# A change to a kernel

A Trainium2 kernel in raw Bass. Each change is traced through the code before it is run; then its result is given, and at the end why.

## The inputs

From the reference program:

~~~python
kernel_name = 'mk_perceiver_d1_seqx_r8_3b9205'
~~~

The reference program's inputs, by name, type and shape:

~~~text
x: float32 [32, 64, 512]
ctx_4096: float32 [32, 128, 512]
L0_xattn_Wq_d: float32 [512, 64]
L0_xattn_W_qk: float32 [64, 512]
L0_xattn_Wkv_d: float32 [512, 32]
L0_xattn_Wv_u: float32 [32, 512]
L0_attn_Wqkv: float32 [512, 384]
L0_attn_bqkv: float32 [384]
L0_attn_Wo: float32 [128, 512]
L0_attn_bo: float32 [512]
L0_ffn_weight: float32 [512, 512]
L0_ffn_hadamard: float32 [512, 512]
~~~

## The kernel

This version passes the check below. Parts that the changes do not touch are left out, as marked.

~~~python
from contextlib import ExitStack
import numpy as np
import concourse.bass as bass
from concourse import mybir
F32 = mybir.dt.float32
BF16 = mybir.dt.bfloat16
ALU = mybir.AluOpType
ACT = mybir.ActivationFunctionType
AX = mybir.AxisListType
P = 128
B, SQ, SKV, E = 32, 64, 128, 512
PAIRS = B // 2
EC = E // P
NH, LAT = 16, 32
LQ = E // 8
D2 = E // 4
EPS = 1e-5
ROUND = 1.5 * 2.0 ** 23
QMAX, QMIN, FLOOR = 7.0, -8.0, 1e-5
FIRST, LAST = 4, 12
END = PAIRS - 1
def perceiver_kernel(nc, x_rows, x_cols, ctx_cols, wq_d, w_qk, wkv_d, wv_u, wqkv, bqkv, wo, bo, weight, hadamard, out):
    with ExitStack() as ctx:
        def sb(name, shape, dt=F32):
            return ctx.enter_context(nc.sbuf_tensor(name, shape, dt))
        def sem(name):
            return ctx.enter_context(nc.semaphore(name))
# ... lines 28 to 44 left out
        tern_t = sb("tern_t", [P, EC, E], BF16)
# ... lines 46 to 50 left out
        scale_row = sb("scale_row", [P, E])
        ident = sb("ident", [P, P])
        ident_b = sb("ident_b", [P, P], BF16)
# ... lines 54 to 57 left out
        round_c = sb("round_c", [P, 1])
# ... lines 59 to 93 left out
        rsum2 = sb("rsum2", [P, 1])
        p2t = sb("p2t", [P, P])
        o2t = sb("o2t", [P, P])
        x3 = sb("x3", [P, 2, E])
        stat3 = sb("stat3", [P, 6])
        mv3 = sb("mv3", [P, 2])
# ... lines 100 to 104 left out
        step_raw = sb("step_raw", [P, 1])
        qinv = sb("qinv", [P, 1])
        qscale = sb("qscale", [P, 1])
        z = sb("z", [P, E])
        qi = sb("qi", [P, E], BF16)
        qi_t = sb("qi_t", [P, EC, P], BF16)
        prod = sb("prod", [P, E])
        res = sb("res", [P, 2, E])
        ps = ctx.enter_context(nc.psum_tensor("ps", [P, 8, 512], F32))
        B1, B2, B3, B4 = 4, 5, 6, 7
        def b2(n):
            return {END: 0, END - 1: 2}.get(n, B2)
        def b3(n):
            return 1 if n == END else B3
        qit_bank = ps[:, B1, :].bitcast(BF16)[:, 0:E]
        ld_w = {k: sem("ld_" + k) for k in ("wq", "wkv", "wqk", "wv", "wqkv", "b", "wo", "w", "had")}
        ld_xt = [sem(f"ld_xt{i}") for i in range(2)]
        ld_ct = [sem(f"ld_ct{i}") for i in range(2)]
        ld_xs = [sem(f"ld_xs{i}") for i in range(2)]
        ld_xr = [sem(f"ld_xr{i}") for i in range(2)]
        res_free = [sem(f"res_free{i}") for i in range(2)]
        (consts_set, ident_set, zero_wv, mean_made, wq_ready, wabs_done, wscale_done, whalf_done, neg_done,
         tern_done, ternt_made, ternt_read, fold_made, wide_done, row_made, row_read, cb_made, const_ready, bvw_done,
         had_pair, had_added, hmean_made, hmean_read, had_ready) = [sem(n) for n in (
            "consts_set", "ident_set", "zero_wv", "mean_made", "wq_ready", "wabs_done", "wscale_done", "whalf_done",
            "neg_done", "tern_done", "ternt_made", "ternt_read", "fold_made", "wide_done", "row_made", "row_read",
            "cb_made", "const_ready", "bvw_done", "had_pair", "had_added", "hmean_made", "hmean_read",
            "had_ready")]
        made = {k: sem("made_" + k) for k in (
            "lat", "qt", "ckv", "s", "pt", "u", "xo", "x2t", "qk", "v", "s2", "p2t", "o2t", "wo", "x3t", "had", "qit", "int")}
        read = {k: sem("read_" + k) for k in (
            "lat", "qt", "ckv", "u", "xo", "x2t", "qk", "v", "p2t", "o2t", "wo", "x3t", "had", "qit", "int")}
        done = {k: sem("done_" + k) for k in (
            "stat1", "mv1", "aux1", "qk_scale", "mx", "nmx", "exp", "sum", "rsum", "xm", "stat2", "mv2", "aux2", "rstd2",
            "x2n", "x2b", "mx2", "nmx2", "exp2", "rsum2", "stat3", "mv3", "aux3", "rstd3", "floor3", "amax", "step", "qinv",
            "qi", "qscale", "res", "ckv_n")}
        def after(eng, s, n):
            if n >= 0:
                eng.wait_ge(s, n + 1)
        def half_after(eng, s, n, half):
            if n >= 0:
                eng.wait_ge(s, n * 2 + 1 + half)
        def loaded(eng, s, n):
            eng.wait_ge(s[n % 2], (n // 2 + 1) * 16)
        block = ctx.enter_context(nc.Block())
        @block.sync
        def _(sp):
            def load_cols(n):
                after(sp, made["lat"], n - 2)
                sp.dma_start(xt[:, n % 2], x_cols[bass.ds(n, 1)].rearrange("o p c t -> (o p) c t")).then_inc(ld_xt[n % 2], 16)
                sp.dma_start(ct[:, n % 2], ctx_cols[bass.ds(n, 1)].rearrange("o p c t -> (o p) c t")).then_inc(ld_ct[n % 2], 16)
            def load_stat_rows(n):
                after(sp, done["stat1"], n - 2)
                sp.dma_start(xs[:, n % 2], x_rows[bass.ds(n, 1)].rearrange("o p e -> (o p) e")).then_inc(ld_xs[n % 2], 16)
            def load_rows(n):
                after(sp, read["xo"], n - 2)
                sp.dma_start(xr[:, n % 2], x_rows[bass.ds(n, 1)].rearrange("o p e -> (o p) e")).then_inc(ld_xr[n % 2], 16)
            def store(n):
                after(sp, done["res"], n)
                sp.dma_start(out[bass.ds(n, 1)].rearrange("o p e -> (o p) e"), res[:, n % 2]).then_inc(res_free[n % 2], 16)
            sp.dma_start(wq_raw[:], wq_d.rearrange("(c p) n -> p c n", p=P)).then_inc(ld_w["wq"], 16)
            sp.dma_start(wkv_s[:], wkv_d.rearrange("(c p) n -> p c n", p=P)).then_inc(ld_w["wkv"], 16)
            load_cols(0)
            for r in range(2):
                sp.dma_start(wqk2[64 * r:64 * r + 64, :], w_qk).then_inc(ld_w["wqk"], 16)
            load_stat_rows(0)
            load_stat_rows(1)
            load_cols(1)
            for s in range(3):
                sp.dma_start(b_qkv[:, s:s + 1], bqkv.rearrange("(s p o) -> s p o", p=P, o=1)[s]).then_inc(ld_w["b"], 16)
            sp.dma_start(bo_row[:], bo.rearrange("(o n) -> o n", o=1).to_broadcast([P, E])).then_inc(ld_w["b"], 16)
            sp.dma_start(w_rows[:], weight.rearrange("(c p) n -> p c n", p=P)).then_inc(ld_w["w"], 16)
            load_cols(2)
            sp.wait_ge(zero_wv, 1)
            for r in range(4):
                sp.dma_start(wv_bd[32 * r:32 * r + 32, :, 32 * r:32 * r + 32],
                             wv_u.rearrange("l (c r d) -> l c r d", c=EC, r=4)[:, :, r, :]).then_inc(ld_w["wv"], 16)
            load_rows(0)
            load_stat_rows(2)
            sp.dma_start(had_s[:], hadamard.rearrange("(c p) n -> p c n", p=P)).then_inc(ld_w["had"], 16)
            sp.dma_start(wqkv_s[:], wqkv.rearrange("(c p) n -> p c n", p=P)).then_inc(ld_w["wqkv"], 16)
            sp.dma_start(wo_s[:], wo).then_inc(ld_w["wo"], 16)
            load_cols(3)
            load_rows(1)
# ... lines 189 to 198 left out
            load_cols(7)
            load_stat_rows(6)
            def rnd(i):
                load_rows(i + 1)
                load_cols(i + 4)
                load_stat_rows(i + 3)
                store(i - 3)
            for i in range(FIRST, LAST):
                rnd(i)
            load_rows(13)
            load_stat_rows(15)
            store(9)
            load_rows(14)
            store(10)
            load_rows(15)
            for n in range(11, PAIRS):
                store(n)
            for p in range(2):
                sp.wait_ge(res_free[p], 16 * (1 + PAIRS // 2))
        @block.gpsimd
        def _(pool):
            G = nc.gpsimd
            G.memset(mean_w[:], 1.0 / E).then_inc(consts_set, 1)
            G.memset(power[:], -0.5).then_inc(consts_set, 1)
            G.memset(ident[:], 0.0).then_inc(ident_set, 1)
            G.memset(ident_b[:], 0.0).then_inc(ident_set, 1)
            G.memset(p2t[:], 0.0).then_inc(consts_set, 1)
            G.memset(round_c[:], ROUND).then_inc(consts_set, 1)
            pool.wait_ge(ident_set, 2)
            for m in (ident, ident_b):
                G.affine_select(out=m[:], in_=m[:], compare_op=ALU.not_equal, fill=1.0, base=0,
                                pattern=[[-1, P]], channel_multiplier=1).then_inc(ident_set, 1)
            G.memset(wv_bd[:], 0.0).then_inc(zero_wv, 1)
            pool.wait_ge(consts_set, 4)
            for p in range(2):
                G.memset(res[:, p, 0:1], 0.0).then_inc(res_free[p], 16)
            def hadamard_sum():
                pool.wait_ge(ld_w["had"], 16)
                G.tensor_tensor(had_sum[:], had_s[:, 0:2, :], had_s[:, 2:4, :], ALU.add).then_inc(had_pair, 1)
                pool.wait_ge(had_pair, 1)
                G.tensor_tensor(had_mean[:], had_sum[:, 0, :], had_sum[:, 1, :], ALU.add).then_inc(had_added, 1)
            def centred(c):
                pool.wait_ge(hmean_read, 1)
                G.tensor_tensor(had_s[:, c, :], had_s[:, c, :], had_sum[:, 0, :], ALU.subtract).then_inc(had_ready, 1)
            def qks(n):
                after(pool, done["aux1"], n)
                half_after(pool, done["exp"], n - 2, 1)
                G.tensor_tensor(qk_scale[:, n % 2:n % 2 + 1], aux1[:], power[:], ALU.pow).then_inc(done["qk_scale"], 1)
            def rst2(n):
                after(pool, done["aux2"], n)
                after(pool, done["x2n"], n - 1)
                G.tensor_tensor(rstd2[:], aux2[:, 0:1], power[:], ALU.pow).then_inc(done["rstd2"], 1)
            def norm2(n):
                after(pool, made["x2t"], n - 1)
                pool.wait_ge(consts_set, 4)
                after(pool, done["rstd2"], n)
                G.tensor_scalar(x2n[:], x2[:], aux2[:, 1:2], rstd2[:], ALU.add, ALU.mult).then_inc(done["x2n"], 1)
            def rst3(n):
                after(pool, done["qscale"], n - 2)
                after(pool, done["aux3"], n)
                G.tensor_tensor(rstd3[:, n % 2:n % 2 + 1], aux3[:], power[:], ALU.pow).then_inc(done["rstd3"], 1)
            def flo3(n):
                after(pool, done["step"], n - 1)
                pool.wait_ge(consts_set, 4)
                after(pool, done["rstd3"], n)
                G.tensor_scalar(floor3[:], aux3[:], rstd3[:, n % 2:n % 2 + 1], FLOOR, ALU.mult, ALU.mult)\
                    .then_inc(done["floor3"], 1)
            def bias2(n):
                if n == 0:
                    pool.wait_ge(const_ready, 1)
                after(pool, read["xo"], n)
                after(pool, read["wo"], n - 1)
                G.tensor_tensor(x2b[:], x2[:], const_row[:], ALU.add).then_inc(done["x2b"], 1)
            def result(n):
                after(pool, read["int"], n)
                loaded(pool, res_free, n)
                G.tensor_tensor(res[:, n % 2], prod[:], x3[:, n % 2], ALU.add).then_inc(done["res"], 1)
            qks(0); qks(1); hadamard_sum(); qks(2); rst2(0); norm2(0); centred(0); centred(1); centred(2); centred(3)
            bias2(0); qks(3); rst2(1); norm2(1); rst3(0); flo3(0); bias2(1); qks(4); rst2(2); norm2(2); result(0)
            rst3(1); flo3(1); bias2(2); qks(5)
            def rnd(i):
                rst2(i - 1); norm2(i - 1); result(i - 3); rst3(i - 2); flo3(i - 2); bias2(i - 1); qks(i + 2)
# ... lines 281 to 287 left out
        def _(act):
            def copy(dst, src):
                return nc.scalar.activation(dst, src, ACT.Copy)
            def latc(n):
                after(act, made["qt"], n - 1)
                after(act, made["ckv"], n - 1)
                after(act, made["lat"], n)
                copy(lat[:], ps[:, B4, 0:P + 2 * SKV]).then_inc(read["lat"], 1)
            def qtc(n):
                after(act, made["s"], n - 2)
                after(act, made["qt"], n)
                copy(q_t[:, n % 2], ps[:, B3, :].rearrange("p (c b q) -> p b c q", c=EC, b=2)).then_inc(read["qt"], 1)
            def ckc(n):
                after(act, made["s"], n - 2)
                after(act, done["ckv_n"], n - 2)
                after(act, made["ckv"], n)
                copy(ckv[:, n % 2], ps[:, B3, 0:2 * SKV]).then_inc(read["ckv"], 1)
            def exps(n, h0, h1):
                if h0 == 0:
                    half_after(act, made["pt"], n - 1, 0)
                    after(act, done["sum"], n - 1)
                    half_after(act, done["nmx"], n, 0)
                elif h0 == 8:
                    half_after(act, made["pt"], n - 1, 1)
                    after(act, done["rsum"], n - 1)
                    half_after(act, done["nmx"], n, 1)
                for h in range(h0, h1):
                    score, scale = ps[:, h // 4, (h % 4) * P:(h % 4) * P + P], qk_scale[:, n % 2:n % 2 + 1]
                    if h >= 8 and n < END:
                        last = nc.scalar.activation(prob[:, h, :], score, ACT.Exp, bias=nmx[:, h:h + 1], scale=scale,
                                                    accum_out=sum_a[:, h:h + 1])
                    else:
                        last = nc.scalar.activation(prob[:, h, :], score, ACT.Exp, bias=nmx[:, h:h + 1], scale=scale)
                if h1 % 8 == 0:
                    last.then_inc(done["exp"], 1)
            def utc(n):
                after(act, made["xo"], n - 1)
                after(act, made["u"], n)
                copy(u_t[:].rearrange("p c (b q) -> p b c q", b=4),
                     ps[:, 0:4, 0:P].rearrange("p b (c q) -> p b c q", c=EC)).then_inc(read["u"], 1)
            def x2tc(n):
                after(act, made["v"], n - 1)
                after(act, made["x2t"], n)
                copy(x2t[:], ps[:, B3, :].rearrange("p (c t) -> p c t", c=EC)).then_inc(read["x2t"], 1)
            def qkc(n):
                if n == 0:
                    act.wait_ge(ld_w["b"], 64)
                after(act, made["s2"], n - 1)
                after(act, made["qk"], n)
                nc.scalar.activation(q2[:], ps[:, B3, 0:P], ACT.Identity, bias=b_qkv[:, 0:1])
                nc.scalar.activation(k2[:], ps[:, B3, P:2 * P], ACT.Identity, bias=b_qkv[:, 1:2]).then_inc(read["qk"], 1)
            def vc(n):
                after(act, made["o2t"], n - 1)
                after(act, made["v"], n)
                copy(v2[:], ps[:, B1, 0:P]).then_inc(read["v"], 1)
            def exp2(n):
                after(act, done["rsum2"], n - 1)
                after(act, made["p2t"], n - 1)
                after(act, done["nmx2"], n)
                nc.scalar.activation(p2[:], ps[:, b2(n), 0:SQ], ACT.Exp, bias=nmx2[:], scale=float(D2) ** -0.5,
                                     accum_out=sum2[:]).then_inc(done["exp2"], 1)
            def p2tc(n):
                after(act, made["o2t"], n - 1)
                after(act, made["p2t"], n)
                for bb in range(2):
                    h = slice(64 * bb, 64 * bb + 64)
                    last = copy(p2t[h, h], ps[h, B4, h])
                last.then_inc(read["p2t"], 1)
            def o2tc(n):
                after(act, made["wo"], n - 1)
                after(act, made["o2t"], n)
                copy(o2t[:], ps[:, b2(n), 0:P]).then_inc(read["o2t"], 1)
            def x3tc(n):
                after(act, made["had"], n - 1)
                after(act, made["x3t"], n)
                copy(x3t[:], ps[:, b2(n), :].rearrange("p (c t) -> p c t", c=EC)).then_inc(read["x3t"], 1)
            def quant(n):
                act.wait_ge(ld_w["wq"], 16)
                after(act, done["qinv"], n)
                after(act, done["qi"], n - 1)
                nc.scalar.activation(z[:], ps[:, b2(n), :], ACT.Identity, bias=round_c[:], scale=qinv[:])\
                    .then_inc(read["had"], 1)
            def hadamard_mean():
                act.wait_ge(hmean_made, 1)
                copy(had_sum[:, 0, :], ps[:, B1, :]).then_inc(hmean_read, 1)
            def scale_copy():
                act.wait_ge(row_made, 1)
                copy(scale_row[:], ps[:, B2, :]).then_inc(row_read, 1)
            def ternary_copy(half):
                act.wait_ge(ternt_made, 1 + half)
                copy(tern_t[:, 2 * half:2 * half + 2, :], ps[:, (B2, B1)[half], :].bitcast(BF16)
                     .rearrange("p (c o) -> p c o", c=2)).then_inc(ternt_read, 1)
            latc(0); ckc(0); qtc(0); latc(1); ckc(1); exps(0, 0, 8); exps(0, 8, 16); qtc(1); latc(2); utc(0); ckc(2)
            scale_copy(); exps(1, 0, 8); exps(1, 8, 16); qtc(2); latc(3); hadamard_mean(); ternary_copy(0); x2tc(0)
            utc(1); qkc(0); exp2(0); ckc(3); vc(0); p2tc(0); exps(2, 0, 2); o2tc(0); exps(2, 2, 8); exps(2, 8, 10)
            x3tc(0); exps(2, 10, 16); qtc(3); x2tc(1); latc(4); ternary_copy(1); utc(2); quant(0); qkc(1); exp2(1)
            ckc(4); vc(1); p2tc(1); exps(3, 0, 2); o2tc(1); exps(3, 2, 8); exps(3, 8, 10); x3tc(1); exps(3, 10, 16)
            qtc(4); x2tc(2); latc(5); utc(3); quant(1); qkc(2); exp2(2); ckc(5); vc(2); p2tc(2)
            def rnd(i):
                exps(i, 0, 2); o2tc(i - 2); exps(i, 2, 8); exps(i, 8, 10); x3tc(i - 2); exps(i, 10, 16)
                qtc(i + 1); x2tc(i - 1); latc(i + 2); utc(i); quant(i - 2); qkc(i - 1); exp2(i - 1); ckc(i + 2)
                vc(i - 1); p2tc(i - 1)
            for i in range(FIRST, LAST):
                rnd(i)
            exps(12, 0, 2); o2tc(10); exps(12, 2, 4); exps(12, 4, 6); exps(12, 6, 8); exps(12, 8, 10)
            x3tc(10); exps(12, 10, 12); exps(12, 12, 14); exps(12, 14, 16); qtc(13); x2tc(11); latc(14)
            utc(12); quant(10); qkc(11); exp2(11); ckc(14); vc(11); p2tc(11); exps(13, 0, 2); o2tc(11)
            exps(13, 2, 4); exps(13, 4, 6); exps(13, 6, 8); exps(13, 8, 10); x3tc(11); exps(13, 10, 12)
            exps(13, 12, 14); exps(13, 14, 16); qtc(14); x2tc(12); latc(15); utc(13); quant(11); qkc(12)
            exp2(12); ckc(15); vc(12); p2tc(12); exps(14, 0, 2); o2tc(12); exps(14, 2, 4); exps(14, 4, 6)
            exps(14, 6, 8); exps(14, 8, 10); exps(14, 10, 12); x3tc(12); exps(14, 12, 14)
            exps(14, 14, 16); qtc(15); utc(14); x2tc(13); quant(12); qkc(13); exps(15, 0, 2); vc(13)
            exps(15, 2, 4); exp2(13); exps(15, 4, 6); p2tc(13); exps(15, 6, 8); o2tc(13); exps(15, 8, 10)
            exps(15, 10, 12); exps(15, 12, 14); exps(15, 14, 16); x2tc(14); x3tc(13); qkc(14); utc(15)
            exp2(14); p2tc(14); vc(14); o2tc(14); x2tc(15); quant(13); qkc(15); x3tc(14); exp2(15)
            p2tc(15); vc(15); o2tc(15); x3tc(15); quant(14); quant(15)
        @block.vector
        def _(dve):
            V = nc.vector
            dve.wait_ge(mean_made, 1)
            dve.wait_ge(ld_w["wq"], 16)
            V.tensor_tensor(wq_c[:], wq_raw[:], ps[:, B4, 0:LQ].unsqueeze(1).to_broadcast([P, EC, LQ]),
                            ALU.subtract).then_inc(wq_ready, 1)
            dve.wait_ge(ident_set, 4)
            V.tensor_reduce(fold[:], ident[:].rearrange("p (r l) -> p l r", r=4), AX.X, ALU.add).then_inc(fold_made, 1)
            dve.wait_ge(fold_made, 1)
            V.tensor_copy(fold4[:], fold[:].unsqueeze(1).to_broadcast([P, 4, LAT])).then_inc(fold_made, 1)
            def wabs():
                dve.wait_ge(ld_w["w"], 16)
                V.tensor_reduce(w_abs[:], w_rows[:], AX.X, ALU.add, apply_absolute_value=True).then_inc(wabs_done, 1)
            def wscale():
                dve.wait_ge(wabs_done, 1)
                V.tensor_scalar(w_scale[:], w_abs[:], 1.0 / E, FLOOR, ALU.mult, ALU.max).then_inc(wscale_done, 1)
                dve.wait_ge(wscale_done, 1)
                V.tensor_scalar(w_half[:], w_scale[:], 0.5, None, ALU.mult)
                V.tensor_scalar(w_nhalf[:], w_scale[:], -0.5, None, ALU.mult).then_inc(whalf_done, 1)
                V.tensor_copy(w_wide[:], w_scale[:].unsqueeze(2).to_broadcast([P, EC, P])).then_inc(wide_done, 1)
            def ternary(c):
                dve.wait_ge(whalf_done, 1)
                if c:
                    dve.wait_ge(tern_done, c)
                V.tensor_scalar(w_neg[:], w_rows[:, c, :], w_nhalf[:, c:c + 1], None, ALU.is_lt).then_inc(neg_done, 1)
                dve.wait_ge(neg_done, c + 1)
                V.scalar_tensor_tensor(tern[:, c, :], w_rows[:, c, :], w_half[:, c:c + 1], w_neg[:], ALU.is_gt,
                                       ALU.subtract).then_inc(tern_done, 1)
            def wide_v_bias():
                dve.wait_ge(ld_w["b"], 64)
                V.tensor_copy(bv_wide[:], b_qkv[:, 2:3].to_broadcast([P, P])).then_inc(bvw_done, 1)
            def const():
                dve.wait_ge(cb_made, 1)
                V.tensor_tensor(const_row[:], ps[:, B1, :], bo_row[:], ALU.add).then_inc(const_ready, 1)
            def st1(n):
                loaded(dve, ld_xs, n)
                V.bn_stats(stat1[:], xs[:, n % 2]).then_inc(done["stat1"], 1)
                dve.wait_ge(ld_w["wq"], 16)
                after(dve, done["stat1"], n)
                V.bn_aggr(mv1[:], stat1[:]).then_inc(done["mv1"], 1)
                after(dve, done["mv1"], n)
                after(dve, done["qk_scale"], n - 1)
                V.tensor_scalar(aux1[:], mv1[:, 1:2], EPS, float(LAT), ALU.add, ALU.mult).then_inc(done["aux1"], 1)
            def largest(n, half):
                h = slice(8 * half, 8 * half + 8)
                after(dve, made["s"], n)
                V.tensor_reduce(mx[:, h, 0], ps[:, 2 * half:2 * half + 2, :].rearrange("p r (c k) -> p (r c) k", c=EC),
                                AX.X, ALU.max).then_inc(done["mx"], 1)
                after(dve, done["qk_scale"], n)
                half_after(dve, done["mx"], n, half)
                V.tensor_scalar(nmx[:, h], mx[:, h, 0], qk_scale[:, n % 2:n % 2 + 1], -1.0, ALU.mult, ALU.mult)\
                    .then_inc(done["nmx"], 1)
            def ckvT(n):
                after(dve, made["u"], n - 1)
                after(dve, read["ckv"], n)
                V.transpose(ckv_n[:].rearrange("p b c l -> p (b c l)"), ckv[:, n % 2, :]).then_inc(done["ckv_n"], 1)
            def turned(n, half):
                after(dve, made["u"], n - 1)
                half_after(dve, done["exp"], n, half)
                V.transpose(prob_t[:, 2 * half:2 * half + 2, :, :, :].rearrange("p r c b q -> p (r c b q)"),
                            prob[:, 8 * half:8 * half + 8, :].rearrange("p h k -> p (h k)")).then_inc(made["pt"], 1)
            def sums(n):
                half_after(dve, done["exp"], n, 0)
                after(dve, done["rsum"], n - 1)
                V.tensor_reduce(sum_a[:, 0:8], prob[:, 0:8, :], AX.X, ALU.add).then_inc(done["sum"], 1)
            def last_sums():
                half_after(dve, done["exp"], END, 1)
                after(dve, done["rsum"], END - 1)
                V.tensor_reduce(sum_a[:, 8:16], prob[:, 8:16, :], AX.X, ALU.add).then_inc(done["sum"], 1)
            def rsums(n):
                half_after(dve, done["exp"], n, 1)
                after(dve, done["sum"], n + (n == END))
                after(dve, done["xm"], n - 1)
                V.reciprocal(rsum[:], sum_a[:].rearrange("p (r c) -> p c r", r=4)).then_inc(done["rsum"], 1)
            def xmul(n):
                after(dve, made["xo"], n)
                after(dve, done["rsum"], n)
                V.tensor_tensor(xm[:], ps[:, b3(n), :].rearrange("p (h d) -> p h d", h=NH),
                                rsum[:].rearrange("p c (r o) -> p (c r) o", o=1).to_broadcast([P, NH, LAT]), ALU.mult)\
                    .then_inc(done["xm"], 1)
            def xadd(n):
                loaded(dve, ld_xr, n)
                after(dve, done["x2n"], n - 1)
                after(dve, done["x2b"], n - 1)
                after(dve, done["xm"], n)
                V.tensor_tensor(x2[:], xm[:].rearrange("p h d -> p (h d)"), xr[:, n % 2], ALU.add).then_inc(read["xo"], 1)
            def st2(n):
                after(dve, read["xo"], n)
                V.bn_stats(stat2[:], x2[:]).then_inc(done["stat2"], 1)
                dve.wait_ge(ld_w["wq"], 16)
                after(dve, done["stat2"], n)
                V.bn_aggr(mv2[:], stat2[:]).then_inc(done["mv2"], 1)
                after(dve, done["x2n"], n - 1)
                after(dve, done["mv2"], n)
                V.tensor_scalar(aux2[:, 1:2], mv2[:, 0:1], -1.0, None, ALU.mult)
                V.tensor_scalar(aux2[:, 0:1], mv2[:, 1:2], EPS, None, ALU.add).then_inc(done["aux2"], 1)
            def max2(n):
                after(dve, made["s2"], n)
                V.tensor_reduce(mx2[:], ps[:, b2(n), 0:SQ], AX.X, ALU.max).then_inc(done["mx2"], 1)
                after(dve, done["mx2"], n)
                V.tensor_scalar(nmx2[:], mx2[:], -float(D2) ** -0.5, None, ALU.mult).then_inc(done["nmx2"], 1)
            def rsum_2(n):
                after(dve, done["exp2"], n)
                after(dve, read["wo"], n - 1)
                V.reciprocal(rsum2[:], sum2[:]).then_inc(done["rsum2"], 1)
            def x3_(n):
                after(dve, made["wo"], n)
                after(dve, done["rsum2"], n)
                after(dve, done["x2b"], n)
                after(dve, done["res"], n - 2)
                V.scalar_tensor_tensor(x3[:, n % 2], ps[:, b2(n), :], rsum2[:], x2b[:], ALU.mult, ALU.add)\
                    .then_inc(read["wo"], 1)
            def st3(n):
                after(dve, read["wo"], n)
                V.bn_stats(stat3[:], x3[:, n % 2]).then_inc(done["stat3"], 1)
                dve.wait_ge(ld_w["wq"], 16)
                after(dve, done["stat3"], n)
                V.bn_aggr(mv3[:], stat3[:]).then_inc(done["mv3"], 1)
                after(dve, done["mv3"], n)
                after(dve, done["floor3"], n - 1)
                V.tensor_scalar(aux3[:], mv3[:, 1:2], EPS, None, ALU.add).then_inc(done["aux3"], 1)
            def absmax(n):
                after(dve, made["had"], n)
                V.tensor_reduce(amax[:], ps[:, b2(n), :], AX.X, ALU.max, apply_absolute_value=True).then_inc(done["amax"], 1)
            def step(n):
                after(dve, done["amax"], n)
                after(dve, done["floor3"], n)
                after(dve, done["qscale"], n - 1)
                V.tensor_scalar(step_raw[:], amax[:], floor3[:], 1.0 / QMAX, ALU.max, ALU.mult).then_inc(done["step"], 1)
                after(dve, done["step"], n)
                V.reciprocal(qinv[:], step_raw[:]).then_inc(done["qinv"], 1)
            def ints(n):
                after(dve, made["qit"], n - 1)
                after(dve, read["had"], n)
                V.tensor_scalar(qi[:], z[:], ROUND, QMAX, ALU.subtract, ALU.min).then_inc(done["qi"], 1)
            def intsT(n):
                after(dve, made["int"], n - 1)
                after(dve, made["qit"], n)
                V.tensor_scalar(qi_t[:], qit_bank.rearrange("p (c t) -> p c t", c=EC), QMIN, None, ALU.max)\
                    .then_inc(read["qit"], 1)
            def qscales(n):
                after(dve, read["int"], n - 1)
                after(dve, done["rstd3"], n)
                V.tensor_scalar(qscale[:], step_raw[:], rstd3[:, n % 2:n % 2 + 1], None, ALU.mult).then_inc(done["qscale"], 1)
            def last_result():
                after(dve, read["int"], END)
                after(dve, done["res"], END - 1)
                loaded(dve, res_free, END)
                V.tensor_tensor(res[:, END % 2], prod[:], x3[:, END % 2], ALU.add).then_inc(done["res"], 1)
            def product(n):
                if n == 0:
                    dve.wait_ge(row_read, 1)
                after(dve, made["int"], n)
                after(dve, done["qscale"], n)
                after(dve, done["res"], n - 1)
                V.scalar_tensor_tensor(prod[:], ps[:, B1, :], qscale[:], scale_row[:], ALU.mult, ALU.mult)\
                    .then_inc(read["int"], 1)
            st1(0); st1(1); largest(0, 0); largest(0, 1); ckvT(0); wabs(); turned(0, 0); wscale(); ternary(0)
            turned(0, 1); ternary(1); sums(0); rsums(0); ternary(2); largest(1, 0); largest(1, 1); st1(2)
            wide_v_bias(); xmul(0); xadd(0); ckvT(1); st2(0); ternary(3); turned(1, 0); turned(1, 1); sums(1); st1(3)
            const(); rsums(1); max2(0); largest(2, 0); largest(2, 1); rsum_2(0); xmul(1); x3_(0); xadd(1); ckvT(2)
            st2(1); turned(2, 0); turned(2, 1); st3(0); absmax(0); st1(4); step(0); sums(2); ints(0); qscales(0)
            rsums(2); max2(1); largest(3, 0); largest(3, 1); rsum_2(1); xmul(2); x3_(1); intsT(0); xadd(2); ckvT(3)
            st2(2); turned(3, 0); product(0); turned(3, 1); st3(1); absmax(1); st1(5); step(1); sums(3); ints(1)
            qscales(1); rsums(3); max2(2)
            def rnd(i):
                largest(i, 0); largest(i, 1); rsum_2(i - 2); xmul(i - 1); x3_(i - 2); intsT(i - 3); xadd(i - 1)
                ckvT(i); st2(i - 1); turned(i, 0); product(i - 3); turned(i, 1); st3(i - 2); absmax(i - 2)
                st1(i + 2); step(i - 2); sums(i); ints(i - 2); qscales(i - 2); rsums(i); max2(i - 1)
            for i in range(FIRST, LAST):
                rnd(i)
            largest(12, 0); largest(12, 1); rsum_2(10); xmul(11); x3_(10); intsT(9); xadd(11); ckvT(12)
            st2(11); turned(12, 0); product(9); turned(12, 1); st3(10); absmax(10); st1(14); step(10)
            sums(12); ints(10); qscales(10); rsums(12); max2(11); largest(13, 0); largest(13, 1)
            rsum_2(11); xmul(12); x3_(11); intsT(10); xadd(12); ckvT(13); st2(12); turned(13, 0)
            product(10); turned(13, 1); st3(11); absmax(11); st1(15); step(11); sums(13); ints(11)
            qscales(11); rsums(13); max2(12); largest(14, 0); intsT(11); largest(14, 1); ckvT(14)
            rsum_2(12); xmul(13); product(11); xadd(13); x3_(12); turned(14, 0); st3(12); st2(13)
            turned(14, 1); sums(14); ckvT(15); rsums(14); absmax(12); step(12); largest(15, 0)
            largest(15, 1); ints(12); max2(13); xmul(14); xadd(14); qscales(12); st2(14); intsT(12)
            rsum_2(13); x3_(13); turned(15, 0); product(12); turned(15, 1); sums(15); last_sums()
            rsums(15); st3(13); max2(14); xmul(15); xadd(15); st2(15); absmax(13); rsum_2(14); step(13)
            x3_(14); ints(13); st3(14); intsT(13); max2(15); qscales(13); product(13); rsum_2(15)
            x3_(15); absmax(14); step(14); ints(14); qscales(14); st3(15); intsT(14); absmax(15)
            step(15); product(14); ints(15); qscales(15); intsT(15); product(15); last_result()
        @block.tensor
        def _(pe):
            pe.wait_ge(consts_set, 4)
            pe.wait_ge(ld_w["wq"], 16)
            for c in range(EC):
                mm = pe.matmul(ps[:, B4, 0:LQ], mean_w[:], wq_raw[:, c, :], start=(c == 0), stop=(c == EC - 1))
            mm.then_inc(mean_made, 1)
            pe.wait_ge(ident_set, 4)
            pe.wait_ge(wq_ready, 1)
            def wide_bias():
                pe.wait_ge(bvw_done, 1)
                pe.wait_ge(ld_w["wo"], 16)
                pe.wait_ge(hmean_read, 1)
                pe.matmul(ps[:, B1, :], bv_wide[:], wo_s[:], start=True, stop=True).then_inc(cb_made, 1)
            def wide_scale():
                pe.wait_ge(wide_done, 1)
                for o in range(EC):
                    mm = pe.matmul(ps[:, B2, o * P:(o + 1) * P], w_wide[:, o, :], ident[:], start=True, stop=True)
                mm.then_inc(row_made, 1)
            def hadamard_mean():
                pe.wait_ge(had_added, 1)
                pe.matmul(ps[:, B1, :], mean_w[:], had_mean[:], start=True, stop=True).then_inc(hmean_made, 1)
            def ternary_turned(half):
                pe.wait_ge(tern_done, EC)
                if half == 0:
                    pe.wait_ge(row_read, 1)
                else:
                    pe.wait_ge(read["v"], 1)
                for c in range(2):
                    for o in range(EC):
                        col = (EC * c + o) * P
                        mm = pe.transpose(ps[:, (B2, B1)[half], :].bitcast(BF16)[:, col:col + P],
                                          tern[:, o, (2 * half + c) * P:(2 * half + c + 1) * P], ident_b[:])
                mm.then_inc(ternt_made, 1)
            def edge(n, lo, hi=PAIRS):
                return not lo <= n < hi
            def cq(n):
                loaded(pe, ld_xt, n)
                if edge(n, 4):
                    after(pe, read["lat"], n - 1)
                else:
                    after(pe, read["p2t"], n - 4)
                for h in range(2):
                    for t in range(2):
                        c = 2 * t + h
                        pe.matmul(ps[64 * t:64 * t + 64, B4, 0:P], wq_c[:, c, :], xt[:, n % 2, c, :],
                                  start=(h == 0), stop=(h == 1))
            def ckvp(n):
                if n == 0:
                    pe.wait_ge(ld_w["wkv"], 16)
                loaded(pe, ld_ct, n)
                for c in range(EC):
                    mm = pe.matmul(ps[32 * c:32 * c + 32, B4, P:P + 2 * SKV], wkv_s[:, c, :], ct[:, n % 2, c, :],
                                   start=True, stop=True)
                mm.then_inc(made["lat"], 1)
# ... lines 645 to 656 left out
            def foldkv(n):
                if n == 0:
                    pe.wait_ge(fold_made, 2)
                after(pe, read["lat"], n)
                if edge(n, 3):
                    after(pe, read["qt"], n - 1)
                else:
                    after(pe, read["qk"], n - 3)
                pe.matmul(ps[:, B3, 0:2 * SKV], fold4[:].rearrange("p r l -> p (r l)"), lat[:, P:P + 2 * SKV],
                          start=True, stop=True).then_inc(made["ckv"], 1)
            def scores(n):
                after(pe, read["qt"], n)
                after(pe, read["ckv"], n)
                after(pe, read["u"], n - 1)
                for c in range(EC):
                    for r in range(4):
                        g = slice(32 * r, 32 * r + 32)
                        for bb in range(2):
                            mm = pe.matmul(ps[64 * bb:64 * bb + 64, r, c * P:(c + 1) * P], q_t[g, n % 2, bb, c, :],
                                           ckv[g, n % 2, bb * SKV:(bb + 1) * SKV], start=True, stop=True)
                mm.then_inc(made["s"], 1)
            def weighted(n):
                pe.wait_ge(ld_w["wq"], 16)
                half_after(pe, made["pt"], n, 1)
                for kb in range(EC):
                    for b in range(4):
                        g = slice(32 * b, 32 * b + 32)
                        for r in range(4):
                            mm = pe.matmul(ps[32 * r:32 * r + 32, b, 0:P].rearrange("p (c q) -> p c q", c=EC),
                                           ckv_n[g, b // 2, kb, :], prob_t[g, r, :, kb, :],
                                           start=(kb == 0), stop=(kb == EC - 1))
                mm.then_inc(made["u"], 1)
            def xo(n):
                if n == 0:
                    pe.wait_ge(ld_w["wv"], 64)
                after(pe, read["u"], n)
                if edge(n, 0, PAIRS - 2) and n < END:
                    after(pe, read["qk"], n - 1)
                elif n < END:
                    after(pe, read["ckv"], n + 2)
                for c in range(EC):
                    mm = pe.matmul(ps[:, b3(n), c * P:(c + 1) * P], u_t[:, c, :], wv_bd[:, c, :], start=True, stop=True)
                mm.then_inc(made["xo"], 1)
            def x2T(n):
                after(pe, done["x2n"], n)
                if not edge(n, 0, PAIRS - 2):
                    after(pe, read["qt"], n + 2)
                if n == END:
                    after(pe, read["qk"], n - 1)
                for c in range(EC):
                    mm = pe.transpose(ps[:, B3, c * P:(c + 1) * P], x2n[:, c * P:(c + 1) * P], ident[:])
                mm.then_inc(made["x2t"], 1)
            def qk(n):
                if n == 0:
                    pe.wait_ge(ld_w["wqkv"], 16)
                after(pe, read["x2t"], n)
                for s in range(2):
                    for c in range(EC):
                        mm = pe.matmul(ps[:, B3, s * P:(s + 1) * P], wqkv_s[:, c, s * P:(s + 1) * P], x2t[:, c, :],
                                       start=(c == 0), stop=(c == EC - 1))
                mm.then_inc(made["qk"], 1)
            def val(n):
                if n == 0:
                    pe.wait_ge(ld_w["wqkv"], 16)
                    pe.wait_ge(const_ready, 1)
                if n == 1:
                    pe.wait_ge(ternt_read, 2)
                after(pe, read["x2t"], n)
                after(pe, read["int"], n - 2)
                for c in range(EC):
                    mm = pe.matmul(ps[:, B1, 0:P], x2t[:, c, :], wqkv_s[:, c, 2 * P:3 * P], start=(c == 0),
                                   stop=(c == EC - 1))
                mm.then_inc(made["v"], 1)
            def s2(n):
                if n == 0:
                    pe.wait_ge(ternt_read, 1)
                if n >= END - 1:
                    after(pe, read["u"], END)
                else:
                    after(pe, read["had"], n - 1)
                after(pe, read["qk"], n)
                for bb in range(2):
                    h = slice(64 * bb, 64 * bb + 64)
                    mm = pe.matmul(ps[h, b2(n), 0:SQ], q2[:, h], k2[:, h], start=True, stop=True)
                mm.then_inc(made["s2"], 1)
            def p2T(n):
                if edge(n, 0, PAIRS - 3):
                    after(pe, read["p2t"], n - 1)
                else:
                    after(pe, read["lat"], n + 3)
                pe.wait_ge(ld_w["wq"], 16)
                after(pe, done["exp2"], n)
                for bb in range(2):
                    h = slice(64 * bb, 64 * bb + 64)
                    mm = pe.matmul(ps[h, B4, h], p2[h, :], ident[h, h], start=True, stop=True)
                mm.then_inc(made["p2t"], 1)
            def o2(n):
                after(pe, read["v"], n)
                after(pe, read["p2t"], n)
                pe.matmul(ps[:, b2(n), 0:P], v2[:], p2t[:], start=True, stop=True).then_inc(made["o2t"], 1)
            def out2(n):
                after(pe, read["o2t"], n)
                pe.matmul(ps[:, b2(n), :], o2t[:], wo_s[:], start=True, stop=True).then_inc(made["wo"], 1)
            def x3T(n):
                after(pe, read["wo"], n)
                for c in range(EC):
                    mm = pe.transpose(ps[:, b2(n), c * P:(c + 1) * P], x3[:, n % 2, c * P:(c + 1) * P], ident[:])
                mm.then_inc(made["x3t"], 1)
            def had(n, c0=0, c1=EC):
                if n == 0:
                    pe.wait_ge(had_ready, EC)
                after(pe, read["x3t"], n)
                for c in range(c0, c1):
                    mm = pe.matmul(ps[:, b2(n), :], x3t[:, c, :], had_s[:, c, :], start=(c == 0), stop=(c == EC - 1))
                if c1 == EC:
                    mm.then_inc(made["had"], 1)
            def qiT(n):
                if edge(n, 0, PAIRS - 1):
                    after(pe, read["int"], n - 1)
                else:
                    after(pe, read["v"], n + 1)
                after(pe, done["qi"], n)
                for c in range(EC):
                    mm = pe.transpose(qit_bank[:, c * P:(c + 1) * P], qi[:, c * P:(c + 1) * P], ident_b[:])
                mm.then_inc(made["qit"], 1)
            def ternary(n):
                after(pe, read["qit"], n)
                for c in range(EC):
                    mm = pe.matmul(ps[:, B1, :], qi_t[:, c, :], tern_t[:, c, :], start=(c == 0), stop=(c == EC - 1))
                mm.then_inc(made["int"], 1)
            cq(0); ckvp(0); foldkv(0); cq(1); qt(0); ckvp(1); scores(0); foldkv(1); cq(2); qt(1); ckvp(2)
            wide_scale(); weighted(0); scores(1); foldkv(2); xo(0); cq(3); qt(2); ckvp(3); hadamard_mean()
            ternary_turned(0); x2T(0); wide_bias(); weighted(1); qk(0); scores(2); s2(0); foldkv(3); val(0); p2T(0)
            xo(1); o2(0); cq(4); out2(0); qt(3); x3T(0); ckvp(4); ternary_turned(1); had(0); x2T(1); weighted(2)
            qk(1); scores(3); s2(1); foldkv(4); val(1); p2T(1); xo(2); o2(1); cq(5); out2(1); qiT(0); qt(4); x3T(1)
            ckvp(5); ternary(0); had(1); x2T(2); weighted(3); qk(2)
            def rnd(i):
                scores(i); s2(i - 2); foldkv(i + 1); val(i - 2); p2T(i - 2); xo(i - 1); o2(i - 2); cq(i + 2)
                out2(i - 2); qiT(i - 3); qt(i + 1); x3T(i - 2); ckvp(i + 2); ternary(i - 3); had(i - 2); x2T(i - 1)
                weighted(i); qk(i - 1)
            for i in range(FIRST, LAST):
                rnd(i)
            scores(12); s2(10); foldkv(13); val(10); p2T(10); xo(11); o2(10); cq(14); out2(10); qiT(9)
            qt(13); x3T(10); ckvp(14); ternary(9); had(10); x2T(11); weighted(12); qk(11); scores(13)
            s2(11); foldkv(14); val(11); p2T(11); xo(12); o2(11); cq(15); out2(11); qiT(10); qt(14)
            x3T(11); ckvp(15); ternary(10); had(11); x2T(12); weighted(13); qk(12); scores(14); s2(12)
            foldkv(15); val(12); p2T(12); qiT(11); xo(13); o2(12); ternary(11); out2(12); qt(15); x3T(12)
            had(12); weighted(14); x2T(13); scores(15); qk(13); val(13); s2(13); xo(14); p2T(13); o2(13)
            qiT(12); out2(13); ternary(12); x2T(14); x3T(13); qk(14); weighted(15); val(14); s2(14)
            xo(15); had(13, 0, 2); p2T(14); had(13, 2, 3); o2(14); had(13, 3, 4); x2T(15); out2(14)
            qk(15); qiT(13); x3T(14); s2(15); ternary(13); had(14, 0, 1); p2T(15); val(15); had(14, 1, 2)
            o2(15); had(14, 2, 3); out2(15); had(14, 3, 4); x3T(15); had(15, 0, 3); qiT(14)
            had(15, 3, 4); ternary(14); qiT(15); ternary(15)
def kernel(x, ctx_4096, L0_xattn_Wq_d, L0_xattn_W_qk, L0_xattn_Wkv_d, L0_xattn_Wv_u, L0_attn_Wqkv, L0_attn_bqkv,
           L0_attn_Wo, L0_attn_bo, L0_ffn_weight, L0_ffn_hadamard):
    import concourse.bacc as bacc
    from concourse.bass_utils import run_bass_kernel_spmd
    x = np.asarray(x)
    cx = np.asarray(ctx_4096)
    x_rows = np.ascontiguousarray(x.reshape(PAIRS, P, E))
    x_cols = np.ascontiguousarray(x.reshape(PAIRS, P, EC, P).transpose(0, 3, 2, 1))
    ctx_cols = np.ascontiguousarray(cx.reshape(PAIRS, 2 * SKV, EC, P).transpose(0, 3, 2, 1))
    named = [("x_rows", x_rows), ("x_cols", x_cols), ("ctx_cols", ctx_cols), ("wq_d", L0_xattn_Wq_d),
             ("w_qk", L0_xattn_W_qk), ("wkv_d", L0_xattn_Wkv_d), ("wv_u", L0_xattn_Wv_u), ("wqkv", L0_attn_Wqkv),
             ("bqkv", L0_attn_bqkv), ("wo", L0_attn_Wo), ("bo", L0_attn_bo), ("weight", L0_ffn_weight),
             ("hadamard", L0_ffn_hadamard)]
    nc = bacc.Bacc("TRN2", target_bir_lowering=False, num_devices=1)
    arrays, args = {}, []
    for name, a in named:
        a = np.ascontiguousarray(a)
        arrays[name] = a
        args.append(nc.dram_tensor(name, a.shape, mybir.dt.from_np(a.dtype), kind="ExternalInput").ap())
    args.append(nc.dram_tensor("y", (PAIRS, P, E), F32, kind="ExternalOutput").ap())
    perceiver_kernel(nc, *args)
    r = run_bass_kernel_spmd(nc, [arrays], core_ids=[0])
    return r.results[0]["y"].reshape(B, SQ, E)
~~~

## The check

Each version is built for the chip and then run in the instruction-level simulator with its race detector on. The run must end, and the outputs must be finite and agree with the reference within bounds. A version can fail by a data race, a semaphore race, a deadlock, NaN or inf, wrong values, a read of memory that it has not written, or a refusal by the build. The simulator fills memory that was never written with NaN and refuses most reads of bytes that still belong to an earlier tile. The race detector takes semaphore waits and drains, with what follows from them, as order. Queue order serves between TensorE's matmuls and transposes, except in the row-tile case below; on another engine it does not order a compute instruction's write after an earlier compute instruction's read, whatever the distance. It also counts as data races, when nothing orders them, two engines on one PSUM bank and 32-partition quadrant, reads included; two matmuls from different row tiles of one tiling mode into one bank and quadrant; and two Pool instructions in which different Q7 cores both read or both write the same 16 partitions, the cores being counted from each operand's start partition. A wait on an engine's compute instruction covers its earlier compute instructions. Most reads of SBUF or PSUM bytes last written under another tensor's name are refused, padding included.

## Change 1, to the kernel above

~~~diff
--- before.py
+++ after.py
@@ -117,6 +117,7 @@
         def b3(n):
             return 1 if n == END else B3
         qit_bank = ps[:, B1, :].bitcast(BF16)[:, 0:E]
+        last_qit = [ps[:, b, :].bitcast(BF16)[:, 0:2 * P] for b in (B1, B3)]
         ld_w = {k: sem("ld_" + k) for k in ("wq", "wkv", "wqk", "wv", "wqkv", "b", "wo", "w", "had")}
         ld_xt = [sem(f"ld_xt{i}") for i in range(2)]
         ld_ct = [sem(f"ld_ct{i}") for i in range(2)]
@@ -159,6 +160,10 @@
             def load_rows(n):
                 after(sp, read["xo"], n - 2)
                 sp.dma_start(xr[:, n % 2], x_rows[bass.ds(n, 1)].rearrange("o p e -> (o p) e")).then_inc(ld_xr[n % 2], 16)
+            def last_store(half):
+                cols = slice(256 * half, 256 * half + 256)
+                after(sp, done["res"], END + half)
+                sp.dma_start(out[END, :, cols], res[:, END % 2, cols]).then_inc(res_free[END % 2], 16)
             def store(n):
                 after(sp, done["res"], n)
                 sp.dma_start(out[bass.ds(n, 1)].rearrange("o p e -> (o p) e"), res[:, n % 2]).then_inc(res_free[n % 2], 16)
@@ -211,10 +216,12 @@
             load_rows(14)
             store(10)
             load_rows(15)
-            for n in range(11, PAIRS):
+            for n in range(11, END):
                 store(n)
+            last_store(0)
+            last_store(1)
             for p in range(2):
-                sp.wait_ge(res_free[p], 16 * (1 + PAIRS // 2))
+                sp.wait_ge(res_free[p], 16 * (1 + PAIRS // 2 + (p == END % 2)))
         @block.gpsimd
         def _(pool):
             G = nc.gpsimd
@@ -367,6 +374,12 @@
                 after(act, done["qi"], n - 1)
                 nc.scalar.activation(z[:], ps[:, b2(n), :], ACT.Identity, bias=round_c[:], scale=qinv[:])\
                     .then_inc(read["had"], 1)
+            def last_quant(half):
+                cols = slice(256 * half, 256 * half + 256)
+                after(act, done["qinv"], END)
+                after(act, done["qi"], END - 1)
+                nc.scalar.activation(z[:, cols], ps[:, b2(END), cols], ACT.Identity, bias=round_c[:], scale=qinv[:])\
+                    .then_inc(read["had"], 1)
             def hadamard_mean():
                 act.wait_ge(hmean_made, 1)
                 copy(had_sum[:, 0, :], ps[:, B1, :]).then_inc(hmean_read, 1)
@@ -400,7 +413,7 @@
             exps(15, 2, 4); exp2(13); exps(15, 4, 6); p2tc(13); exps(15, 6, 8); o2tc(13); exps(15, 8, 10)
             exps(15, 10, 12); exps(15, 12, 14); exps(15, 14, 16); x2tc(14); x3tc(13); qkc(14); utc(15)
             exp2(14); p2tc(14); vc(14); o2tc(14); x2tc(15); quant(13); qkc(15); x3tc(14); exp2(15)
-            p2tc(15); vc(15); o2tc(15); x3tc(15); quant(14); quant(15)
+            p2tc(15); vc(15); o2tc(15); x3tc(15); quant(14); last_quant(0); last_quant(1)
         @block.vector
         def _(dve):
             V = nc.vector
@@ -537,6 +550,15 @@
                 after(dve, made["qit"], n - 1)
                 after(dve, read["had"], n)
                 V.tensor_scalar(qi[:], z[:], ROUND, QMAX, ALU.subtract, ALU.min).then_inc(done["qi"], 1)
+            def last_ints(half):
+                cols = slice(256 * half, 256 * half + 256)
+                after(dve, made["qit"], END - 1)
+                after(dve, read["had"], END + half)
+                V.tensor_scalar(qi[:, cols], z[:, cols], ROUND, QMAX, ALU.subtract, ALU.min).then_inc(done["qi"], 1)
+            def last_intsT(half):
+                after(dve, made["int"], END - 1)
+                after(dve, made["qit"], END + half)
+                V.tensor_scalar(qi_t[:, 2 * half:2 * half + 2, :], last_qit[half].rearrange("p (c t) -> p c t", c=2), QMIN, None, ALU.max).then_inc(read["qit"], 1)
             def intsT(n):
                 after(dve, made["int"], n - 1)
                 after(dve, made["qit"], n)
@@ -546,11 +568,16 @@
                 after(dve, read["int"], n - 1)
                 after(dve, done["rstd3"], n)
                 V.tensor_scalar(qscale[:], step_raw[:], rstd3[:, n % 2:n % 2 + 1], None, ALU.mult).then_inc(done["qscale"], 1)
-            def last_result():
-                after(dve, read["int"], END)
+            def last_product(half):
+                cols = slice(256 * half, 256 * half + 256)
+                after(dve, made["int"], END + half)
+                after(dve, done["qscale"], END)
                 after(dve, done["res"], END - 1)
+                V.scalar_tensor_tensor(prod[:, cols], ps[:, (B1, B4)[half], cols], qscale[:], scale_row[:, cols], ALU.mult, ALU.mult)\
+                    .then_inc(read["int"], 1)
                 loaded(dve, res_free, END)
-                V.tensor_tensor(res[:, END % 2], prod[:], x3[:, END % 2], ALU.add).then_inc(done["res"], 1)
+                after(dve, read["int"], END + half)
+                V.tensor_tensor(res[:, END % 2, cols], prod[:, cols], x3[:, END % 2, cols], ALU.add).then_inc(done["res"], 1)
             def product(n):
                 if n == 0:
                     dve.wait_ge(row_read, 1)
@@ -586,7 +613,8 @@
             rsums(15); st3(13); max2(14); xmul(15); xadd(15); st2(15); absmax(13); rsum_2(14); step(13)
             x3_(14); ints(13); st3(14); intsT(13); max2(15); qscales(13); product(13); rsum_2(15)
             x3_(15); absmax(14); step(14); ints(14); qscales(14); st3(15); intsT(14); absmax(15)
-            step(15); product(14); ints(15); qscales(15); intsT(15); product(15); last_result()
+            step(15); product(14); last_ints(0); last_ints(1); qscales(15)
+            last_intsT(0); last_intsT(1); last_product(0); last_product(1)
         @block.tensor
         def _(pe):
             pe.wait_ge(consts_set, 4)
@@ -779,6 +807,22 @@
                 for c in range(EC):
                     mm = pe.transpose(qit_bank[:, c * P:(c + 1) * P], qi[:, c * P:(c + 1) * P], ident_b[:])
                 mm.then_inc(made["qit"], 1)
+            def last_qiT(half):
+                after(pe, read["int"], END - 1)
+                after(pe, read["qk"], END)
+                after(pe, done["qi"], END + half)
+                for c in range(2 * half, 2 * half + 2):
+                    mm = pe.transpose(last_qit[half][:, (c - 2 * half) * P:(c - 2 * half + 1) * P],
+                                      qi[:, c * P:(c + 1) * P], ident_b[:])
+                mm.then_inc(made["qit"], 1)
+            def last_ternary(half):
+                cols = slice(256 * half, 256 * half + 256)
+                after(pe, read["p2t"], END)
+                after(pe, read["qit"], END + 1)
+                for c in range(EC):
+                    mm = pe.matmul(ps[:, (B1, B4)[half], cols], qi_t[:, c, :], tern_t[:, c, cols], start=(c == 0),
+                                   stop=(c == EC - 1))
+                mm.then_inc(made["int"], 1)
             def ternary(n):
                 after(pe, read["qit"], n)
                 for c in range(EC):
@@ -806,7 +850,8 @@
             xo(15); had(13, 0, 2); p2T(14); had(13, 2, 3); o2(14); had(13, 3, 4); x2T(15); out2(14)
             qk(15); qiT(13); x3T(14); s2(15); ternary(13); had(14, 0, 1); p2T(15); val(15); had(14, 1, 2)
             o2(15); had(14, 2, 3); out2(15); had(14, 3, 4); x3T(15); had(15, 0, 3); qiT(14)
-            had(15, 3, 4); ternary(14); qiT(15); ternary(15)
+            had(15, 3, 4); ternary(14); last_qiT(0); last_qiT(1)
+            last_ternary(0); last_ternary(1)
 def kernel(x, ctx_4096, L0_xattn_Wq_d, L0_xattn_W_qk, L0_xattn_Wkv_d, L0_xattn_Wv_u, L0_attn_Wqkv, L0_attn_bqkv,
            L0_attn_Wo, L0_attn_bo, L0_ffn_weight, L0_ffn_hadamard):
     import concourse.bacc as bacc
~~~

### Trace

1. The hunks, in order.
- `last_qit`: bf16 views of 256 elements (512 bytes) at the start of banks B1 = 4 and B3 = 6.
- `last_store(half)`: waits on `done["res"]`, stores 256 columns of `res[:, 1]`, adds 16 to `res_free[1]`.
- SP tail: `store` runs over 11..14, then two half stores. The final wait on `res_free[1]` rises from 144 to 160.
- `last_quant(half)`: ACT, bank 0 columns to `z` columns, increments `read["had"]`. It replaces `quant(15)`.
- `last_ints(half)`, `last_intsT(half)`: DVE, `z` to `qi`, then `last_qit[half]` to half of `qi_t`.
- `last_product(half)`: DVE, replaces `product(15)` and `last_result`. It reads B1 or B4 = 7 and writes halves of `prod` and `res`.
- DVE tail: `qscales(15)` now follows both `last_ints`.
- `last_qiT(half)`, `last_ternary(half)`: PE, writing B1/B3, then B1 columns 0:256 and B4 columns 256:512.

2. Can ACT start `last_quant` too early? It waits `done["qinv"]` ≥ 16. `step(15)` produces that after `absmax(15)`, which waits `made["had"]` ≥ 16. Bank 0 is therefore complete, and DVE has finished reading it. No later DVE or PE instruction uses bank 0, so the reads by ACT meet no other engine there. `qinv` is written once more only in `step(15)`, so both halves read a stable value. The dropped `ld_w["wq"]` wait was met on this queue by `quant(0)`. `round_c` comes from Pool behind `consts_set`, and is ordered through `flo3` and `floor3` to `qinv`.

3. `z` and `qi`. `last_quant` waits `done["qi"]` ≥ 15, the increment of `ints(14)`, so the old `z` has been read. `read["had"]` stands at 15 after `quant(14)`, then 16 and 17. `last_ints(0)` waits for 16 and reads columns 0:256 while ACT may write 256:512, which are disjoint bytes. `last_ints(1)` waits for 17. Both wait `made["qit"]` ≥ 15, the end of `qiT(14)`, which read the old `qi`.

4. `last_qiT`. `done["qi"]` goes to 16 and 17; the waits are `END + half` + 1 = 16 and 17. Half 0 transposes chunks 0 and 1, i.e. `qi` columns 0:256, into view columns 0:128 and 128:256. Half 1 transposes chunks 2 and 3 (columns 256:512) into the same offsets of the B3 view. Inputs and output are bf16 with runs of 128, the same kind of transpose as `qiT`.

5. Is B1 free for half 0? `read["int"]` ≥ 15 is the read by `product(14)`. `vc(15)` read B1 earlier: `qiT(14)` has `after(pe, read["v"], n + 1)`, i.e. ≥ 16. B1 is free.

6. Is B3 free for half 1? Its last users are `x2tc(15)` and `qkc(15)` on ACT. `after(pe, read["qk"], END)` needs 16, and `qkc` carries the increment on its second activation, so the first one is covered. `xmul(15)` uses bank `b3(15)` = 1. `xmul(14)` read B3, but `x2T(14)` waits `x2n` 14, which follows it. No reader remains.

7. Could DVE and PE meet in one bank? `last_intsT(0)` needs `made["qit"]` ≥ 16 and reads B1 while PE writes B3. `last_intsT(1)` needs 17 and reads B3. `last_ternary(0)` overwrites B1, but waits `after(pe, read["qit"], END + 1)`, i.e. 17: fourteen-plus-one earlier reads give 15, the halves give 16 and 17. So both halves of `qi_t` are written and both views have been read before any matmul. The separate view in B3 is what lets half 1 be produced beside the read of half 0.

8. `qi_t` reuse: `last_intsT` waits `made["int"]` ≥ 15, the completion of `ternary(14)`. The shapes are `[128, 2, 128]` on both sides, written to chunks 0:2 and 2:4.

9. `last_ternary`. Half 0 writes B1 columns 0:256 over all four chunks, half 1 writes B4 columns 256:512. Each has `start` on c = 0 and is the only open group in its bank. By the Trainium skill's PSUM page, `first_mm` clears the bits of the whole bank but leaves data; B1's result is in another bank than B4's group, so nothing is lost. B4's last reader is `p2tc(15)`, and `after(pe, read["p2t"], END)` needs 16, its increment. That also covers `p2T(15)`, the row-tiled writer of B4, and `latc(15)` sits earlier on ACT. While DVE reads B1 for product 0, PE writes only B4.

10. `last_product(0)`: `made["int"]` ≥ 16, `done["qscale"]` ≥ 16, `done["res"]` ≥ 15. The last is Pool's `result(14)`, the reader of the old `prod`. The product raises `read["int"]` to 16, and the add waits for 16 before reading `prod` columns 0:256. Half 1 waits 17 for both `made["int"]` and `read["int"]`, on disjoint columns. `x3[:, 1]` was written by `x3_(15)`, and `st3(15)` waited `read["wo"]` ≥ 16 on DVE. The second product input is `scale_row` in SBUF, so only one tensor input is from PSUM. B4 columns are read at the same 256:512 at which they were written.

11. `qscales(15)` waits `read["int"]` ≥ 15 and `rstd3`; moving it behind `last_ints` shares no bytes with them. `step_raw` from `step(15)` stays unchanged, and that `step` was waited on before `qinv`.

12. `res_free[1]`: Pool's initial 16 plus stores 1, 3, ..., 13 (seven) is 128. `loaded(dve, res_free, END)` asks (15 // 2 + 1) × 16 = 128. Can the increments of `last_store(0)` falsely meet the wait in `last_product(1)`? The same DVE queue already passed 128 before its first half add, and that store issues only after this add. The wait was already satisfied by ordered increments, so no semaphore race arises.

13. `done["res"]`: Pool gives 15, DVE waits for that and then gives 16 and 17. `last_store` waits 16 and 17. `store(14)`'s wait for 15 is met by Pool alone. Store 0 reads columns 0:256 while DVE writes 256:512. Two stores in flight share a semaphore, but the only wait that depends on either is for the full 160 = 128 + 32. `res_free[0]` ends at 16 + 8 × 16 = 144 = 16 × 9. `out[END, :, cols]` is `[128, 256]`, matching the source; together the halves cover the last pair.

14. Deadlock walk. PE: `had(15,3,4)`, `ternary(14)`, `last_qiT(0)`. `ternary(14)` needs `intsT(14)`, which DVE issues before `absmax(15)`. `absmax(15)` needs the finished `had(15)`, already ahead of `ternary(14)`. DVE then runs `step(15)`, `product(14)` and `last_ints`; ACT needs only `qinv` and `qi` 15. `last_intsT` needs `last_qiT`, whose waits are all behind. Pool's `result(14)` needs `read["int"]` 15 and `res_free[0]` 128, neither dependent on the new code. Pool's tail is left out but unchanged. No cycle forms.

15. Weighing. Every count comes out to its awaited value and the arithmetic per element is unchanged. The riskiest new access is the write of B1 and B4 by `last_ternary`; `after(pe, read["qit"], END + 1)` and `after(pe, read["p2t"], END)` close it. The version is expected to pass.

Verdict before the run: it passes the check (chance of passing: 93 in 100).

### Result

The version passed the check.

## Why change 1 passed

A near version failed with a data race:

~~~text
PsumBankConflict: PSUM bank conflict (core 0): PE WRITE(ps) and the earlier DVE READ(ps) both use PSUM bank 4, partitions 0-31, and nothing orders them: the earlier instruction is DVE instruction #531 and engine PE is only synchronized with DVE instructions through #529.
Prior Instruction I-3111 : DVE TensorScalarPtr wait:S[made_qit]>=16 out=[dt.bfloat16@qi_t_set:[[512, 128], [1, 256]]] in=[dt.bfloat16@ps_set+4096:[[8192, 128], [1, 256]], -8] op0=AluOpType.max reverse0=False op1=AluOpType.bypass reverse1=False apply_transpose=False is_tensor_scalar_addr=False is_scalar_tensor_tensor=False is_tensor_tensor_scan=False negate_second_output=False  update:S[read_qit]++1
[cut]
~~~

From that version to this one:

~~~diff
--- before.py
+++ after.py
@@ -118,4 +118,5 @@
             return 1 if n == END else B3
         qit_bank = ps[:, B1, :].bitcast(BF16)[:, 0:E]
+        last_qit = [ps[:, b, :].bitcast(BF16)[:, 0:2 * P] for b in (B1, B3)]
         ld_w = {k: sem("ld_" + k) for k in ("wq", "wkv", "wqk", "wv", "wqkv", "b", "wo", "w", "had")}
         ld_xt = [sem(f"ld_xt{i}") for i in range(2)]
@@ -558,6 +559,5 @@
                 after(dve, made["int"], END - 1)
                 after(dve, made["qit"], END + half)
-                V.tensor_scalar(qi_t[:, 2 * half:2 * half + 2, :], qit_bank.rearrange("p (c t) -> p c t", c=EC)
-                                [:, 2 * half:2 * half + 2, :], QMIN, None, ALU.max).then_inc(read["qit"], 1)
+                V.tensor_scalar(qi_t[:, 2 * half:2 * half + 2, :], last_qit[half].rearrange("p (c t) -> p c t", c=2), QMIN, None, ALU.max).then_inc(read["qit"], 1)
             def intsT(n):
                 after(dve, made["int"], n - 1)
@@ -810,7 +810,9 @@
             def last_qiT(half):
                 after(pe, read["int"], END - 1)
+                after(pe, read["qk"], END)
                 after(pe, done["qi"], END + half)
                 for c in range(2 * half, 2 * half + 2):
-                    mm = pe.transpose(qit_bank[:, c * P:(c + 1) * P], qi[:, c * P:(c + 1) * P], ident_b[:])
+                    mm = pe.transpose(last_qit[half][:, (c - 2 * half) * P:(c - 2 * half + 1) * P],
+                                      qi[:, c * P:(c + 1) * P], ident_b[:])
                 mm.then_inc(made["qit"], 1)
             def last_ternary(half):
~~~

The riskiest place is the second half of the last transpose. DVE runs `last_intsT(0)` once `made["qit"]` reaches 16, while PE goes on to `last_qiT(1)`, held only by `done["qi"]` ≥ 17 and waits met earlier.

In the near version both halves used `qit_bank`, in bank 4. The message shows this: the DVE read waits for `made_qit` ≥ 16 at `ps_set+4096`, and PE is synchronized with DVE only through #529, against read #531. Counting back over `qscales(15)`, #529 is `last_ints(1)`, the source of count 17. The PE write is cut from the message; it is likely `last_qiT(1)`. Disjoint columns do not help: the check and the Trainium skill's PSUM page both guard by bank and quadrant.

Here `last_qit` puts half 1 in B3 = 6, so bank 4 is only read while bank 6 is written. B3 is free through `after(pe, read["qk"], END)`, which covers `qkc(15)` and the earlier `x2tc(15)` on ACT. `last_ternary(0)` returns to B1 only after `after(pe, read["qit"], END + 1)`, count 17, when both views have been read. Half 1 of the products goes to B4, freed by `after(pe, read["p2t"], END)`.

On a chip. No chip run of this version is shown, and a pass in the simulator leaves that open.

The trace in hindsight. The forecast was right. Step 7 decided it: it asked whether DVE and PE meet in one bank, and found half 1 in B3 beside the read of B1, then 17 on `read["qit"]` before B1 is rewritten. Step 6 supplied the other half, 16 on `read["qk"]` to free B3. Recounted, `res_free[1]` is 16 + 7 × 16 = 128 before the half stores and 160 after; `res_free[0]` ends at 144. The pass settles for the checker the reuse of B4 in step 9 and the two stores in flight in step 13. Step 14 noted that Pool's tail is left out, and leaned on it being unchanged.

To carry over. When a last step is split into halves so that one engine reads half 0 while TensorE writes half 1, check that the halves lie in different PSUM banks or different 32-partition quadrants, or that a wait separates them; disjoint columns are not enough. For each bank borrowed, find the wait on its last reader.
